# A change to a kernel

A Trainium2 kernel in Tile. Each change is traced through the code before it is run; then its result is given, and at the end why.

## The inputs

From the reference program:

~~~python
kernel_name = 'mk_adj_seq_d2_adj_512_3ed22e'
def setup_inputs(seed: int = 0):
    np.random.seed(seed)
    _w = jnp.asarray
    def _rec_inputs():
        import jax
        import jax.numpy as jnp
        _gk = jax.random.key(seed)
        x = 7.22e-05 + 1 * jax.random.normal(jax.random.fold_in(_gk, 1), (64, 256, 512), jnp.float32)
        _a = jax.random.bernoulli(jax.random.fold_in(_gk, 2), 0.03125, (64, 256, 256))
        _a = jnp.logical_or(_a, jnp.swapaxes(_a, -1, -2))
        _a = jnp.logical_or(_a, jnp.eye(256, dtype=bool))
        _af = _a.astype(jnp.float32)
        adj = _af
        return x, adj
    x, adj = _rec_inputs()
    def _L0_gnn_setup():
        import jax, jax.numpy as jnp
        import numpy as np
        BS, N, H = (8, 2048, 512)
        NEG_INF = -1000000000.0
        LEAKY_SLOPE = 0.01
        key = jax.random.key(seed)
        ks = jax.random.split(key, 8)
        feats = jax.random.normal(ks[0], (BS, N, H), dtype=jnp.float32)
        adj = jax.random.randint(ks[1], (BS, N, N), 0, 2).astype(jnp.float32)
        adj = jnp.maximum(adj, jnp.eye(N, dtype=jnp.float32)[None])
        s = 1.0 / np.sqrt(H)
        return {'feats': feats, 'adj_mat': adj, 'fc_w': jax.random.normal(ks[2], (H, H), dtype=jnp.float32) * s, 'fc_b': jax.random.normal(ks[3], (H,), dtype=jnp.float32) * s, 'q_w': jax.random.normal(ks[4], (1, H), dtype=jnp.float32) * s, 'q_b': jax.random.normal(ks[5], (1,), dtype=jnp.float32) * s, 'k_w': jax.random.normal(ks[6], (1, H), dtype=jnp.float32) * s, 'k_b': jax.random.normal(ks[7], (1,), dtype=jnp.float32) * s}
    _L0_gnn_all = _L0_gnn_setup()
    _L0_gnn_in = {k: v for k, v in _L0_gnn_all.items() if k in ('fc_w', 'fc_b', 'q_w', 'q_b', 'k_w', 'k_b', )}
    del _L0_gnn_all
    def _L1_gnn_setup():
        import jax, jax.numpy as jnp
        import numpy as np
        NUM_HEADS = 8
        EPS = 1e-09
        key = jax.random.key(seed)
        ks = jax.random.split(key, 8)
        B, N, D = (2, 2048, 512)
        s = 1.0 / np.sqrt(D)
        x = jax.random.normal(ks[0], (B, N, D), dtype=jnp.float32)
        adjacency = jax.random.uniform(ks[1], (B, N, N), dtype=jnp.float32)
        W_q = jax.random.normal(ks[2], (D, D), dtype=jnp.float32) * s
        W_k = jax.random.normal(ks[3], (D, D), dtype=jnp.float32) * s
        W_v = jax.random.normal(ks[4], (D, D), dtype=jnp.float32) * s
        b_q = jnp.zeros((D,), jnp.float32)
        b_k = jnp.zeros((D,), jnp.float32)
        b_v = jnp.zeros((D,), jnp.float32)
        w_g = jax.random.normal(ks[5], (2 * D,), dtype=jnp.float32) * (1.0 / np.sqrt(2 * D))
        b_g = jnp.zeros((), jnp.float32)
        return {'x': x, 'adjacency': adjacency, 'W_q': W_q, 'b_q': b_q, 'W_k': W_k, 'b_k': b_k, 'W_v': W_v, 'b_v': b_v, 'w_g': w_g, 'b_g': b_g}
    _L1_gnn_all = _L1_gnn_setup()
    _L1_gnn_in = {k: v for k, v in _L1_gnn_all.items() if k in ('W_q', 'b_q', 'W_k', 'b_k', 'W_v', 'b_v', 'w_g', 'b_g', )}
    del _L1_gnn_all
    return {
        "x": x,
        "adj": adj,
        "L0_gnn_fc_w": _L0_gnn_in["fc_w"],
        "L0_gnn_fc_b": _L0_gnn_in["fc_b"],
        "L0_gnn_q_w": _L0_gnn_in["q_w"],
        "L0_gnn_q_b": _L0_gnn_in["q_b"],
        "L0_gnn_k_w": _L0_gnn_in["k_w"],
        "L0_gnn_k_b": _L0_gnn_in["k_b"],
        "L1_gnn_W_q": _L1_gnn_in["W_q"],
        "L1_gnn_b_q": _L1_gnn_in["b_q"],
        "L1_gnn_W_k": _L1_gnn_in["W_k"],
        "L1_gnn_b_k": _L1_gnn_in["b_k"],
        "L1_gnn_W_v": _L1_gnn_in["W_v"],
        "L1_gnn_b_v": _L1_gnn_in["b_v"],
        "L1_gnn_w_g": _L1_gnn_in["w_g"],
        "L1_gnn_b_g": _L1_gnn_in["b_g"],
    }
~~~

## The kernel

This version passes the check below.

~~~python
from contextlib import ExitStack
import concourse.bass as bass
import concourse.tile as tile
from concourse import act_sets
from concourse import mybir
from concourse.bass import ts
from concourse.masks import make_identity
from concourse._compat import with_exitstack
F32 = mybir.dt.float32
I32 = mybir.dt.int32
AF = mybir.ActivationFunctionType
ALU = mybir.AluOpType
AX = mybir.AxisListType
ENGINES = {getattr(mybir.EngineType, e) for e in ("PE", "DVE", "Activation", "Pool", "SP")}
P = 128
LOWEST = -3.4028234663852886e38
R_LOW, R_HIGH = 1e-20, 1e25
@with_exitstack
def kernel_body(
    ctx: ExitStack,
    tc: tile.TileContext,
    x: bass.AP,
    adj: bass.AP,
    fc_w: bass.AP,
    fc_b: bass.AP,
    q_w: bass.AP,
    q_b: bass.AP,
    k_w: bass.AP,
    k_b: bass.AP,
    W_q: bass.AP,
    b_q: bass.AP,
    W_k: bass.AP,
    b_k: bass.AP,
    W_v: bass.AP,
    b_v: bass.AP,
    w_g: bass.AP,
    b_g: bass.AP,
    out: bass.AP,
):
    nc = tc.nc
    NB, N, D = x.shape
    NH = 8
    HD = D // NH
    B = 32
    RS = P // 4
    NC = D // P
    TPG = N // P
    GP = 2
    T = GP * TPG
    TOK = GP * N
    NG = NB // GP
    SCALE = 1.0 / HD**0.5
    HALF = D // 2
    xf = x.rearrange("b n d -> (b n) d")
    af = adj.rearrange("b n m -> (b n) m")
    of = out.rearrange("b n d -> (b n) d")
    const = ctx.enter_context(tc.tile_pool(name="const", bufs=1))
    both = [i for i, a in enumerate(act_sets.SETS) if a.name == "natural_log_exp_and_others"]
    nc.scalar.add_instruction(
        mybir.InstLoadActFuncSet(
            name=nc.get_next_instruction_name(), act_func_set_id=both[0], ins=[], outs=[]
        )
    )
    ident = const.tile([P, P], F32, tag="ident", name="ident")
    make_identity(nc, ident)
    eps = const.tile([P, 1], F32, tag="eps", name="eps")
    nc.gpsimd.memset(eps, 1e-9)
    def column(src, tag, pool=const, q=nc.sync):
        t = pool.tile([P, NC], F32, tag=tag, name=tag)
        q.dma_start(t, src.rearrange("(c p) -> p c", p=P))
        return t
    def row(src, tag, pool=const):
        n = src.shape[0]
        t = pool.tile([P, n], F32, tag=tag, name=tag)
        nc.sync.dma_start(t, src.unsqueeze(0).to_broadcast([P, n]))
        return t
    def weights(src, tag, pool):
        t = pool.tile([P, NC, D], F32, tag=tag, name=tag)
        nc.sync.dma_start(t, src.rearrange("(c p) d -> p c d", p=P))
        return t
    def transposed_weights(w, pool, psum, copy):
        t = pool.tile([P, NC, D], F32, tag="fcT", name="fcT")
        for hc in range(NC):
            pt = psum.tile([P, 512], F32, tag="bank", name=f"pfc_{hc}")
            for oc in range(NC):
                nc.tensor.transpose(pt[:, ts(oc, P)], w[:, oc, ts(hc, P)], ident)
            copy(t[:, hc, :], pt)
        return t
    wk_row = const.tile([P, D], F32, tag="wk_row", name="wk_row")
    wq_row = const.tile([P, D], F32, tag="wq_row", name="wq_row")
    kqc = const.tile([P, 1], F32, tag="kqc", name="kqc")
    recip0 = const.tile([P, NG, T], F32, tag="recip0", name="recip0")
    recip1 = const.tile([P, NG, GP, 2, N // B], F32, tag="recip1", name="recip1")
    def fast():
        main = ExitStack()
        with main:
            one = main.enter_context(tc.tile_pool(name="one", bufs=1))
            wts = main.enter_context(tc.tile_pool(name="wts", bufs=1))
            two = main.enter_context(tc.tile_pool(name="two", bufs=2))
            four = main.enter_context(tc.tile_pool(name="four", bufs=4))
            six = main.enter_context(tc.tile_pool(name="six", bufs=6))
            ps = main.enter_context(
                tc.tile_pool(name="ps", bufs=4, space=bass.MemoryType.PSUM)
            )
            psc = main.enter_context(
                tc.tile_pool(name="psc", bufs=2, space=bass.MemoryType.PSUM)
            )
            def bank(name):
                return ps.tile([P, 512], F32, tag="bank", name=name)
            def pair(name):
                return psc.tile([P, 2, 512], F32, tag="pair", name=name)
            dram = main.enter_context(
                tc.tile_pool(name="dram", bufs=2, space=bass.MemoryType.DRAM)
            )
            def load_adj(g):
                a_sb = one.tile([P, TPG, GP * N // B, B], F32, tag="adj", name=f"adj_{g}")
                src = af[ts(g, TOK), :].rearrange(
                    "(b r) (j q c) -> q r j b c", r=B, q=P // B, c=B
                )
                for q in range(P // B):
                    nc.sync.dma_start(a_sb[q * B : (q + 1) * B], src[q])
                return a_sb
            def load_x(g):
                x_sb = one.tile([P, T, D], F32, tag="x", name=f"x_{g}")
                nc.sync.dma_start(x_sb, xf[ts(g, TOK), :].rearrange("(t p) d -> p t d", p=P))
                return x_sb
            ones = const.tile([P, 2, RS], F32, tag="ones", name="ones")
            nc.gpsimd.memset(ones, 0.0)
            for n in range(2):
                nc.gpsimd.memset(ones[:, n, n : n + 1], 1.0)
            fc_nat = one.tile([P, T, D], F32, tag="xT", name="fc_nat")
            nc.scalar.dma_start(fc_nat, fc_w.rearrange("(c p) h -> p c h", p=P))
            qw_col = column(q_w.rearrange("a h -> (a h)"), "qw_col")
            kw_col = column(k_w.rearrange("a h -> (a h)"), "kw_col")
            fcb_col = column(fc_b, "fcb_col")
            qb = row(q_b, "qb")
            kb = row(k_b, "kb")
            x_0, adj_0 = load_x(0), load_adj(0)
            wq_sb = weights(W_q, "wq", wts)
            wk_sb = weights(W_k, "wk", wts)
            wv_sb = weights(W_v, "wv", wts)
            bq_col = column(b_q, "bq_col")
            bk_col = column(b_k, "bk_col")
            wgc_row = row(w_g[D : 2 * D], "wgc_row")
            bv_col = column(b_v, "bv_col")
            def row_of_x(col, dst, name):
                pw = bank(name)
                for oc in range(NC):
                    nc.tensor.matmul(
                        pw, lhsT=col[:, oc : oc + 1].to_broadcast([P, P]), rhs=fc_nat[:, oc, :],
                        start=(oc == 0), stop=(oc == NC - 1),
                    )
                nc.scalar.copy(dst, pw)
            def constant():
                pk = bank("pk")
                for n, col in enumerate((qw_col, kw_col)):
                    for oc in range(NC):
                        nc.tensor.matmul(
                            pk[:, 0:1], lhsT=col[:, oc : oc + 1].to_broadcast([P, P]),
                            rhs=fcb_col[:, oc : oc + 1],
                            start=(n == 0 and oc == 0), stop=(n == 1 and oc == NC - 1),
                        )
                nc.vector.scalar_tensor_tensor(kqc, pk[:, 0:1], qb, kb, ALU.add, ALU.add)
            def block(w, r, c):
                return w[:, 2 * r : 2 * r + 2, c * HALF : (c + 1) * HALF]
            def blocks_of_weights(w, name):
                a11, a12, a21, a22 = (block(w, f, o) for o, f in ((0, 0), (0, 1), (1, 0), (1, 1)))
                s = wts.tile([P, 3, 2, HALF], F32, tag=f"{name}_s", name=f"{name}_s")
                nc.vector.tensor_tensor(s[:, 1], a11, a21, ALU.subtract)
                nc.vector.tensor_tensor(a21, a21, a22, ALU.add)
                nc.vector.tensor_tensor(s[:, 0], a21, a11, ALU.subtract)
                nc.vector.tensor_tensor(s[:, 2], a12, s[:, 0], ALU.subtract)
                return {1: a11, 2: a12, 3: s[:, 2], 4: a22, 5: a21, 6: s[:, 0], 7: s[:, 1]}
            def blocks_of_tokens(xT, name):
                b11, b12, b21, b22 = (block(xT, f, k) for f, k in ((0, 0), (0, 1), (1, 0), (1, 1)))
                s = one.tile([P, 4, 2, N], F32, tag="tb", name=name)
                sums = ((b12, b11), (b22, s[:, 0]), (b22, b12), (b21, s[:, 1]))
                def issue(n):
                    nc.vector.tensor_tensor(s[:, n], *sums[n], ALU.subtract)
                return {1: b11, 2: b21, 3: b22, 4: s[:, 3], 5: s[:, 0], 6: s[:, 1], 7: s[:, 2]}, issue
            class Product:
                def __init__(self, name, a, b, out, rows, bias=None):
                    self.name, self.a, self.b, self.out = name, a, b, out
                    self.rows, self.bias = rows, bias
                def add(self, n, dst, start):
                    l, r = (self.b[n], self.a[n]) if self.rows else (self.a[n], self.b[n])
                    for m in range(2):
                        for k in range(2):
                            nc.tensor.matmul(
                                dst[:, m, :], lhsT=l[:, k, ts(m, P)], rhs=r[:, k, :],
                                start=(start and m == 0 and k == 0), stop=(m == 1 and k == 1),
                                skip_group_check=True,
                            )
                def fresh(self, n):
                    dst = bank(f"{self.name}_{n}").rearrange("p (m k) -> p m k", m=2)
                    self.add(n, dst, True)
                    return dst
                def read(self, dst, src, o):
                    if self.bias is None:
                        nc.scalar.copy(dst, src)
                        return
                    for m in range(2):
                        nc.scalar.activation(
                            dst[:, m], src[:, m], AF.Identity,
                            bias=self.bias[:, 2 * o + m : 2 * o + m + 1],
                        )
                def keep(self, src, o, n):
                    s = four.tile([P, 2, HALF], F32, tag="s", name=f"{self.name}_s{n}")
                    self.read(s, src, o)
                    return s
                def sum(self, o, k, src, s):
                    nc.vector.tensor_tensor(self.out(o, k), src, s, ALU.add)
                def p1(self):
                    self.r = self.fresh(1)
                def keep_1(self):
                    self.s1 = self.keep(self.r, 0, 1)
                def p2(self):
                    self.r1 = self.fresh(2)
                def sum_00(self):
                    self.sum(0, 0, self.r1, self.s1)
                def p6(self):
                    self.add(6, self.r, False)
                    self.s2 = self.keep(self.r, 1, 2)
                def p7(self):
                    self.r2 = self.fresh(7)
                def p5(self):
                    self.add(5, self.r, False)
                    self.s4 = self.keep(self.r, 1, 4)
                def sum_11(self):
                    self.sum(1, 1, self.r2, self.s4)
                def p3(self):
                    self.add(3, self.r, False)
                    self.read(self.out(0, 1), self.r, 0)
                def p4(self):
                    self.add(4, self.r2, False)
                def sum_10(self):
                    self.sum(1, 0, self.r2, self.s2)
            class Mixed(Product):
                def __init__(self, name, a, b, out, to, r):
                    super().__init__(name, a, b, out, True)
                    self.to, self.recip = to, r
                def keep(self, src, o, n):
                    k = n // 4
                    s = four.tile([P, 2, HALF], F32, tag="s", name=f"{self.name}_s{n}")
                    for m in range(2):
                        nc.scalar.mul(s[:, m], src[:, m], self.recip[:, TPG * k + m : TPG * k + m + 1])
                    nc.gpsimd.tensor_tensor(s, s, self.out(o, k), ALU.add)
                    return s
                def sum(self, o, k, src, s):
                    dst = self.to(o, k)
                    for m in range(2):
                        nc.vector.scalar_tensor_tensor(
                            dst[:, m], src[:, m], self.recip[:, TPG * k + m : TPG * k + m + 1],
                            s[:, m], ALU.mult, ALU.add,
                        )
                def p3(self):
                    self.add(3, self.r, False)
                def sum_01(self):
                    self.sum(0, 1, self.r, self.out(0, 1))
            def dot_rows(src, w_row, init, dst, name):
                junk = one.tile([P, D], F32, tag="junk", name=name)
                nc.vector.tensor_tensor_reduce(
                    out=junk, in0=src, in1=w_row, scale=1.0, scalar=init,
                    op0=ALU.mult, op1=ALU.add, accum_out=dst,
                )
            class Group:
                def __init__(self, g):
                    self.g = g
                    self.kq = two.tile([P, 2, T], F32, tag="kq", name=f"kq_{g}")
                def load_adj(self):
                    self.a = load_adj(self.g)
                def load_x(self):
                    self.x = load_x(self.g)
                def dot_k(self, t):
                    dot_rows(
                        self.x[:, t, :], wk_row, kqc, self.kq[:, 0, t : t + 1], f"jk_{self.g}_{t}"
                    )
                def dot_q(self, t):
                    dot_rows(
                        self.x[:, t, :], wq_row, 0.0, self.kq[:, 1, t : t + 1], f"jq_{self.g}_{t}"
                    )
                def adjt(self):
                    g = self.g
                    self.am = two.tile([P, TPG, GP, N], F32, tag="am", name=f"am_{g}")
                    self.e0 = one.tile([P, TPG, GP, N], F32, tag="e0", name=f"e0_{g}")
                    flat = "p j g i -> p (j g i)"
                    am, e0 = self.am.rearrange(flat), self.e0.rearrange(flat)
                    nc.vector.transpose(am, self.a.rearrange("p j b c -> p (j b c)"))
                    nc.vector.tensor_scalar(e0, am, 1.0, 1e9, ALU.subtract, ALU.mult)
                def add_eps(self):
                    am = self.am.rearrange("p j g i -> p (j g i)")
                    nc.scalar.activation(am, am, AF.Identity, bias=eps)
                def queries(self):
                    pt = bank(f"qrow_{self.g}")
                    for t in range(T):
                        nc.tensor.transpose(
                            pt[:, ts(t, P)], self.kq[:, 1, t : t + 1].to_broadcast([P, P]),
                            ident,
                        )
                    self.qrow = one.tile([P, P, T], F32, tag="qrow", name=f"qrow_{self.g}")
                    nc.scalar.copy(self.qrow.rearrange("p n t -> p t n"), pt.rearrange("p (t n) -> p t n", t=T))
                def spread(self):
                    q = dram.tile([TOK], F32, tag="q", name=f"q_{self.g}")
                    nc.sync.dma_start(q.rearrange("(p t) -> p t", p=P), self.kq[:, 1, :])
                    self.qrow = one.tile([P, P, T], F32, tag="qrow", name=f"qrow_{self.g}")
                    nc.sync.dma_start(
                        self.qrow.rearrange("p n t -> p (n t)"),
                        q.unsqueeze(0).to_broadcast([P, TOK]),
                    )
                def weights(self, jc):
                    e = self.e0[:, jc].rearrange("p g i -> p (g i)")
                    for gr in range(GP):
                        t = gr * TPG + jc
                        eg = self.e0[:, jc, gr].rearrange("p (t n) -> p t n", t=TPG)
                        nc.vector.scalar_tensor_tensor(
                            eg, self.qrow[:, :, ts(gr, TPG)].rearrange("p n t -> p t n"),
                            self.kq[:, 0, t : t + 1], eg, ALU.add, ALU.add,
                        )
                    nc.vector.scalar_tensor_tensor(e, e, 0.01, e, ALU.mult, ALU.max)
                    nc.scalar.activation(e, e, AF.Exp)
                def sums(self):
                    sm = bank(f"sm0_{self.g}")[:, 0:P]
                    for jc in range(TPG):
                        for t in range(T):
                            gr, ic = divmod(t, TPG)
                            nc.tensor.matmul(
                                sm[ts(t, RS), :], lhsT=ones[:, 0, :], rhs=self.e0[:, jc, gr, ts(ic, P)],
                                start=(jc == 0), stop=(jc == TPG - 1), tile_position=(0, t * RS),
                            )
                    self.sms = one.tile([P, P], F32, tag="sms", name=f"sms_{self.g}")
                    nc.scalar.copy(self.sms, sm)
                def recip(self):
                    pt = bank(f"rc_{self.g}")[:, 0:P]
                    nc.tensor.transpose(pt, self.sms, ident)
                    nc.vector.reciprocal(
                        recip0[:, self.g, :], pt.rearrange("p (t r) -> p t r", t=T)[:, :, 0]
                    )
                def mix(self, c):
                    g = self.g
                    if c == 0:
                        def of_tokens(src):
                            return lambda o, k: src[
                                :, TPG * k : TPG * (k + 1), o * HALF : (o + 1) * HALF
                            ]
                        self.yT = one.tile([P, NC, TOK], F32, tag="xT", name=f"yT_{g}")
                        self.x1 = one.tile([P, T, D], F32, tag="x1", name=f"x1_{g}")
                        b, self.ysum = blocks_of_tokens(self.yT, f"tb_{g}")
                        self.pf = Mixed(
                            f"pf_{g}", a_w["fc"], b, of_tokens(self.x), of_tokens(self.x1), recip0[:, g, :]
                        )
                    y = bank(f"y_{g}_{c}")
                    for gr in range(GP):
                        for j in range(TPG):
                            nc.tensor.matmul(
                                y[:, ts(gr, N)], lhsT=self.x[:, gr * TPG + j, ts(c, P)],
                                rhs=self.e0[:, j, gr, :],
                                start=(gr == 0 and j == 0), stop=(gr == GP - 1 and j == TPG - 1),
                                skip_group_check=True,
                            )
                    nc.scalar.copy(self.yT[:, c, :], y)
                def x1t(self, t):
                    g = self.g
                    if not hasattr(self, "x1T"):
                        def to(dst):
                            return lambda o, k: block(dst, o, k)
                        def to_v(o, k):
                            return self.v[:, TPG * k : TPG * (k + 1), o * HALF : (o + 1) * HALF]
                        self.x1T = one.tile([P, NC, TOK], F32, tag="xT", name=f"x1T_{g}")
                        self.c = two.tile([P, T], F32, tag="c", name=f"c_{g}")
                        self.qT = one.tile([P, NC, TOK], F32, tag="qT", name=f"qT_{g}")
                        self.kT = one.tile([P, NC, TOK], F32, tag="kT", name=f"kT_{g}")
                        self.v = one.tile([P, T, D], F32, tag="v", name=f"v_{g}")
                        b, self.xsum = blocks_of_tokens(self.x1T, f"t1b_{g}")
                        self.pv = Product(f"pv_{g}", a_w["v"], b, to_v, True)
                        self.pq = Product(f"pq_{g}", a_w["q"], b, to(self.qT), False, bq_col)
                        self.pk = Product(f"pk_{g}", a_w["k"], b, to(self.kT), False, bk_col)
                    pt = bank(f"x1Tp_{g}_{t}")
                    for c in range(NC):
                        nc.tensor.transpose(pt[:, ts(c, P)], self.x1[:, t, ts(c, P)], ident)
                    for c in range(NC):
                        nc.scalar.activation(
                            self.x1T[:, c, ts(t, P)], pt[:, ts(c, P)], AF.Identity,
                            bias=fcb_col[:, c : c + 1],
                        )
                def keys(self, t):
                    dot_rows(
                        self.x1[:, t, :], wgc_row, 0.0, self.c[:, t : t + 1], f"jc_{self.g}_{t}"
                    )
                def residual(self, gr):
                    self.xv = one.tile([P, NC, N], F32, tag="oTs", name=f"xv_{self.g}_{gr}")
                    for c in range(NC):
                        nc.scalar.activation(
                            self.xv[:, c], self.x1T[:, c, ts(gr, N)], AF.Identity,
                            bias=bv_col[:, c : c + 1],
                        )
                def turn_residual(self, gr):
                    if gr == 0:
                        self.xb = {}
                    self.xb[gr] = two.tile([P, NC * N], F32, tag="xb", name=f"xb_{self.g}_{gr}")
                    nc.vector.transpose(self.xb[gr], self.xv.rearrange("p c i -> p (c i)"))
                def scores(self, u):
                    g, (gr, hg) = self.g, divmod(u, 2)
                    if u == 0:
                        self.e, self.esum, self.oTs, self.sms1 = {}, {}, {}, {}
                    for jc in range(TPG):
                        t = gr * TPG + jc
                        sc = pair(f"sc_{g}_{u}_{jc}").rearrange("p a (b i) -> p a b i", b=2)
                        for pr in range(2):
                            for par in range(2):
                                rows = slice(par * HD, (par + 1) * HD)
                                nc.tensor.matmul(
                                    sc[:, par, pr, :],
                                    lhsT=self.kT[rows, 2 * hg + pr, ts(t, P)],
                                    rhs=self.qT[rows, 2 * hg + pr, ts(gr, N)],
                                    start=True,
                                    stop=True,
                                )
                        e = six.tile([P, 2, 2, N], F32, tag="e", name=f"e_{g}_{u}_{jc}")
                        nc.scalar.activation(e, sc, AF.Exp, bias=self.c[:, t : t + 1], scale=SCALE)
                        self.e[u, jc] = e
                def factor(self, u, jc):
                    ef = self.e[u, jc].rearrange("p a b i -> p (a b) i")
                    nc.vector.tensor_tensor(
                        ef, ef,
                        self.am[:, jc, u // 2, :].unsqueeze(1).to_broadcast([P, 4, N]), ALU.mult,
                    )
                def both(self, u):
                    self.esum[u] = two.tile([P, 2, 2, N], F32, tag="es", name=f"es_{self.g}_{u}")
                    nc.vector.tensor_tensor(self.esum[u], self.e[u, 0], self.e[u, 1], ALU.add)
                def attend(self, gr):
                    g = self.g
                    self.oTs[gr] = one.tile([P, 2, 512], F32, tag="oTs", name=f"oTs_{g}_{gr}")
                    for hg in range(2):
                        po = bank(f"oT_{g}_{gr}_{hg}")
                        oT = po.rearrange("p (r i) -> p r i", r=2)
                        for pr in range(2):
                            for jc in range(TPG):
                                for par in range(2):
                                    h = 4 * hg + 2 * pr + par
                                    nc.tensor.matmul(
                                        oT[par * HD : (par + 1) * HD, pr, :],
                                        lhsT=self.v[:, gr * TPG + jc, ts(h, HD)],
                                        rhs=self.e[2 * gr + hg, jc][:, par, pr, :],
                                        start=(jc == 0),
                                        stop=(jc == TPG - 1),
                                    )
                        nc.scalar.copy(self.oTs[gr][:, hg, :], po)
                    sm = bank(f"sm_{g}_{gr}")[:, 0:N]
                    for hg in range(2):
                        for n in range(4):
                            nc.tensor.matmul(
                                sm[ts(n, RS), :], lhsT=ones[:, hg, :],
                                rhs=self.esum[2 * gr + hg][:, n // 2, n % 2, :],
                                start=(hg == 0), stop=(hg == 1), tile_position=(0, n * RS),
                                skip_group_check=True,
                            )
                    self.sms1[gr] = one.tile([P, N], F32, tag="sms1", name=f"sms1_{g}_{gr}")
                    nc.scalar.copy(self.sms1[gr], sm)
                def turn(self, gr):
                    g = self.g
                    self.osb = two.tile([P, NC * N], F32, tag="osb", name=f"osb_{g}_{gr}")
                    nc.vector.transpose(self.osb, self.oTs[gr].rearrange("p a i -> p (a i)"))
                    self.st = one.tile([P, N], F32, tag="st", name=f"st_{g}_{gr}")
                    nc.vector.transpose(self.st, self.sms1[gr])
                def divide(self, gr):
                    g, nb = self.g, N // B
                    rc = recip1[:, g, gr]
                    nc.vector.reciprocal(rc, self.st.rearrange("p (b c) -> p c b", c=B)[:, 0:2, :])
                    rs = two.tile([P, 2, 2, nb], F32, tag="rs", name=f"rs_{g}_{gr}")
                    nc.vector.tensor_copy(rs, rc.unsqueeze(2).to_broadcast([P, 2, 2, nb]))
                    for q in range(4):
                        m = q ^ 1
                        nc.vector.tensor_copy(
                            rs[q * B : (q + 1) * B, :, m % 2, :], rc[m * B : (m + 1) * B]
                        )
                    blocks = self.osb.rearrange("p (m c) -> p m c", c=B)
                    nc.vector.tensor_tensor(
                        blocks, blocks,
                        rs.rearrange("p a n b -> p (a n b)").unsqueeze(2).to_broadcast(
                            [P, NC * nb, B]
                        ), ALU.mult,
                    )
                def complete(self, gr):
                    nc.vector.tensor_tensor(self.osb, self.osb, self.xb[gr], ALU.add)
                def store(self, gr):
                    dst = of[ts(self.g * GP + gr, N), :].rearrange(
                        "(b r) (n q c) -> q r n b c", r=B, q=P // B, c=B
                    )
                    src = self.osb.rearrange("p (n b c) -> p n b c", n=NC, c=B)
                    for q in range(P // B):
                        nc.sync.dma_start(dst[q], src[q * B : (q + 1) * B])
            def in_range(lo, hi, name):
                n0, n1 = (hi - lo) * T, (hi - lo) * T * NH
                ok = two.tile([P, n0 + n1], F32, tag="es", name=f"ok_{name}")
                for src, a, b in ((recip0[:, lo:hi].rearrange("p g t -> p (g t)"), 0, n0),
                                  (recip1[:, lo:hi].rearrange("p g a h b -> p (g a h b)"), n0, n0 + n1)):
                    nc.vector.tensor_scalar(ok[:, a:b], src, R_LOW, None, ALU.is_ge)
                    nc.vector.scalar_tensor_tensor(
                        ok[:, a:b], src, R_HIGH, ok[:, a:b], ALU.is_le, ALU.mult
                    )
                okp = const.tile([P, 1], F32, tag=f"okp_{name}", name=f"okp_{name}")
                nc.vector.tensor_reduce(okp, ok, AX.X, ALU.min)
                return okp
            def step(a, f, n):
                def of(group):
                    def issue(pieces):
                        for piece in pieces.split():
                            name, *args = piece.split(":")
                            if group is None:
                                continue
                            target = group
                            if "." in name:
                                part, name = name.split(".")
                                target = getattr(group, part)
                            getattr(target, name)(*map(int, args))
                    return issue
                A, F, X = of(a), of(f), of(n)
                X("load_adj")
                A("pv.sum_11 scores:0 pv.p3 pv.p4 factor:0:0 factor:0:1 pv.sum_10 both:0")
                A("scores:1")
                F("mix:0 mix:1")
                A("factor:1:0 factor:1:1 both:1")
                F("ysum:0 mix:2 mix:3")
                A("scores:2 attend:0")
                F("sums ysum:1 ysum:2 ysum:3")
                A("factor:2:0 factor:2:1 turn:0")
                F("pf.p1 recip pf.keep_1 pf.p2 pf.p6")
                A("both:2")
                F("pf.sum_00 pf.p7 pf.p5")
                A("divide:0 complete:0 scores:3")
                F("pf.sum_11 pf.p3")
                A("factor:3:0")
                F("pf.sum_01 pf.p4 pf.sum_10")
                A("factor:3:1 both:3")
                X("load_x")
                A("store:0")
                if a is None:
                    a_w["v"] = blocks_of_weights(wv_sb, "v")
                F("x1t:2 x1t:3 x1t:0 x1t:1")
                A("attend:1")
                F("xsum:0 xsum:1 xsum:2 xsum:3 keys:2 keys:3 keys:0 keys:1")
                F("pq.p1 pq.keep_1 pq.p2 pq.sum_00 pq.p6 pq.p7")
                X("dot_q:0 dot_q:1 dot_q:2 dot_q:3 spread")
                A("turn:1")
                F("pq.p5 pk.p1 pk.keep_1 pq.sum_11")
                A("divide:1 complete:1 store:1")
                F("pq.p3 pq.p4 pq.sum_10")
                X("adjt")
                F("pk.p2 pk.p6 pk.sum_00 pk.p7 pk.p5 residual:0")
                X("dot_k:0 dot_k:1 dot_k:2 dot_k:3")
                F("pk.sum_11 turn_residual:0 pv.p1 pv.keep_1 pk.p3 residual:1 pk.p4 pk.sum_10")
                F("turn_residual:1")
                X("add_eps")
                F("pv.p2 pv.p6 pv.sum_00 pv.p7 pv.p5")
                X("weights:0 weights:1")
            def last_step(a):
                def A(pieces):
                    for piece in pieces.split():
                        name, *args = piece.split(":")
                        target = a
                        if "." in name:
                            part, name = name.split(".")
                            target = getattr(a, part)
                        getattr(target, name)(*map(int, args))
                A("pv.sum_11 scores:0 pv.p3 pv.p4 factor:0:0 factor:0:1 pv.sum_10 scores:1")
                A("both:0 factor:1:0 factor:1:1 both:1 scores:2 factor:2:0 factor:2:1 both:2")
                A("attend:0 scores:3 turn:0 factor:3:0 factor:3:1 both:3")
                A("attend:1 divide:0 complete:0 store:0 turn:1 divide:1 complete:1 store:1")
            with tc.manual_schedule(engines=ENGINES):
                f = Group(0)
                f.x, f.a = x_0, adj_0
                row_of_x(qw_col, wq_row, "pq_row")
                for t in range(T):
                    f.dot_q(t)
                f.adjt()
                f.add_eps()
                row_of_x(kw_col, wk_row, "pk_row")
                constant()
                for t in range(T):
                    f.dot_k(t)
                fcT = transposed_weights(fc_nat, wts, ps, nc.scalar.copy)
                f.queries()
                f.weights(0)
                f.weights(1)
                a, a_w = None, {}
                for name, wt in (("fc", fcT), ("q", wq_sb), ("k", wk_sb)):
                    a_w[name] = blocks_of_weights(wt, name)
                for g in range(NG):
                    n = Group(g + 1) if g + 1 < NG else None
                    step(a, f, n)
                    a, f = f, n
                    if g == NG - 2:
                        ok_0 = in_range(0, NG - 4, "0")
                last_step(a)
            okp = in_range(NG - 4, NG, "1")
            nc.vector.tensor_tensor(okp, okp, ok_0, ALU.min)
            pk = bank("pok")
            nc.tensor.transpose(pk[0:1, 0:P], okp, ident)
            oks = one.tile([1, 2], F32, tag="oks", name="oks")
            nc.vector.tensor_reduce(oks[:, 0:1], pk[0:1, 0:P], AX.X, ALU.min)
            nc.vector.tensor_copy(flag, oks[:, 0:1])
    def general(pool):
        w = dict(
            fcb_row=row(fc_b, "fcb_row", pool), bv_row=row(b_v, "bv_row", pool),
            wga_row=row(w_g[0:D], "wga_row", pool), wgc_row=row(w_g[D : 2 * D], "gwgc_row", pool),
            bg=row(b_g, "bg", pool), bq_col=column(b_q, "gbq_col", pool),
            bk_col=column(b_k, "gbk_col", pool),
        )
        w["wv_sb"] = weights(W_v, "gwv", pool)
        w["wq_sb"] = weights(W_q, "gwq", pool)
        w["wk_sb"] = weights(W_k, "gwk", pool)
        fc_nat = weights(fc_w, "gfc", pool)
        with tc.tile_pool(name="gwps", bufs=2, space=bass.MemoryType.PSUM) as wps:
            fcT = transposed_weights(fc_nat, pool, wps, nc.vector.tensor_copy)
        with tc.For_i(0, NG, 1) as g, ExitStack() as stack:
            one = stack.enter_context(tc.tile_pool(name="gone", bufs=1))
            ps = stack.enter_context(
                tc.tile_pool(name="gps", bufs=4, space=bass.MemoryType.PSUM)
            )
            def bank(name):
                return ps.tile([P, 512], F32, tag="gbank", name=name)
            def tile_of(shape, name):
                return one.tile([P, *shape], F32, tag=name, name=name)
            tok = bass.ds(g * TOK, TOK)
            x_sb = tile_of([T, D], "gx")
            nc.sync.dma_start(x_sb, xf[tok, :].rearrange("(t p) d -> p t d", p=P))
            a_sb = tile_of([T, N], "ga")
            nc.sync.dma_start(a_sb, af[tok, :].rearrange("(t p) m -> p t m", p=P))
            def transposed(src, name):
                dst = tile_of([NC, TOK], name)
                for c in range(NC):
                    pt = bank(f"{name}p{c}")
                    for t in range(T):
                        nc.tensor.transpose(pt[:, ts(t, P)], src[:, t, ts(c, P)], ident)
                    nc.vector.tensor_copy(dst[:, c, :], pt)
                return dst
            def product(dst, lhsT, rhs):
                for c in range(NC):
                    nc.tensor.matmul(
                        dst, lhsT=lhsT(c), rhs=rhs(c), start=(c == 0), stop=(c == NC - 1)
                    )
            def dots(src, w_row, init, name):
                dst = tile_of([T], name)
                for t in range(T):
                    junk = tile_of([D], "gjunk")
                    nc.vector.tensor_tensor_reduce(
                        out=junk, in0=src[:, t, :], in1=w_row, scale=1.0, scalar=init,
                        op0=ALU.mult, op1=ALU.add, accum_out=dst[:, t : t + 1],
                    )
                return dst
            def as_row(col, name):
                pt = bank(f"{name}p")
                for t in range(T):
                    nc.tensor.transpose(
                        pt[:, ts(t, P)], col[:, t : t + 1].to_broadcast([P, P]), ident
                    )
                dst = tile_of([TOK], name)
                nc.vector.tensor_copy(dst, pt)
                return dst
            def softmax(e, sums):
                mx = tile_of([1], "gmx")
                nc.vector.tensor_reduce(mx, e, AX.X, ALU.max, negate=True)
                nc.scalar.activation(e, e, AF.Exp, bias=mx, accum_out=sums)
            xT = transposed(x_sb, "gxT")
            kcol = dots(x_sb, wk_row, kqc, "gk")
            qcol = dots(x_sb, wq_row, 0.0, "gq")
            krow = as_row(kcol, "gkr")
            fpg = tile_of([T, D], "gfp")
            e0 = tile_of([T, N], "ge0")
            sm = tile_of([T], "gsm")
            neg = tile_of([T, N], "gneg")
            nc.vector.tensor_scalar(neg, a_sb, 1.0, 1e9, ALU.subtract, ALU.mult)
            for t in range(T):
                pf = bank(f"gpf{t}")
                product(pf, lambda c: xT[:, c, ts(t, P)], lambda c: fcT[:, c, :])
                nc.vector.tensor_tensor(fpg[:, t, :], pf, w["fcb_row"], ALU.add)
                e = e0[:, t, :]
                nc.vector.scalar_tensor_tensor(
                    e, krow[:, ts(t // TPG, N)], qcol[:, t : t + 1], neg[:, t, :],
                    ALU.add, ALU.add,
                )
                nc.vector.scalar_tensor_tensor(e, e, 0.01, e, ALU.mult, ALU.max)
                softmax(e, sm[:, t : t + 1])
            nc.vector.reciprocal(sm, sm)
            e0T = tile_of([TPG, TOK], "ge0T")
            for j in range(TPG):
                pt = bank(f"gpe{j}")
                for t in range(T):
                    nc.tensor.transpose(pt[:, ts(t, P)], e0[:, t, ts(j, P)], ident)
                nc.vector.tensor_copy(e0T[:, j, :], pt)
            x1 = tile_of([T, D], "gx1")
            for t in range(T):
                po = bank(f"gpo{t}")
                for j in range(TPG):
                    nc.tensor.matmul(
                        po, lhsT=e0T[:, j, ts(t, P)], rhs=fpg[:, (t // TPG) * TPG + j, :],
                        start=(j == 0), stop=(j == TPG - 1),
                    )
                nc.vector.scalar_tensor_tensor(
                    x1[:, t, :], po, sm[:, t : t + 1], x_sb[:, t, :], ALU.mult, ALU.add
                )
            x1T = transposed(x1, "gx1T")
            acol = dots(x1, w["wga_row"], w["bg"], "gac")
            ccol = dots(x1, w["wgc_row"], 0.0, "gcc")
            crow = as_row(ccol, "gcr")
            bm = tile_of([T, N], "gbm")
            nc.scalar.activation(bm, a_sb, AF.Ln, bias=eps)
            for t in range(T):
                nc.vector.scalar_tensor_tensor(
                    bm[:, t, :], crow[:, ts(t // TPG, N)], acol[:, t : t + 1], bm[:, t, :],
                    ALU.add, ALU.add,
                )
            qT = tile_of([NC, TOK], "gqT")
            kT = tile_of([NC, TOK], "gkT")
            for dst, wt, b, s in (
                (qT, w["wq_sb"], w["bq_col"], SCALE), (kT, w["wk_sb"], w["bk_col"], 1.0)
            ):
                for dc in range(NC):
                    pp = bank(f"gpp{dc}")
                    product(pp, lambda c: wt[:, c, ts(dc, P)], lambda c: x1T[:, c, :])
                    nc.vector.tensor_scalar(
                        dst[:, dc, :], pp, b[:, dc : dc + 1], s, ALU.add, ALU.mult
                    )
            v = tile_of([T, D], "gv")
            for t in range(T):
                pp = bank(f"gpv{t}")
                product(pp, lambda c: x1T[:, c, ts(t, P)], lambda c: w["wv_sb"][:, c, :])
                nc.vector.tensor_tensor(v[:, t, :], pp, w["bv_row"], ALU.add)
            og = tile_of([T, D], "gog")
            for t in range(T):
                j0 = (t // TPG) * TPG
                for h in range(NH):
                    rows = slice((h % 2) * HD, (h % 2 + 1) * HD)
                    sc = bank(f"gsc{t}_{h}")
                    nc.tensor.matmul(
                        sc[:, 0:N], lhsT=qT[rows, h // 2, ts(t, P)],
                        rhs=kT[rows, h // 2, j0 * P : j0 * P + N], start=True, stop=True,
                    )
                    e = tile_of([N], "ge")
                    nc.vector.tensor_tensor(e, sc[:, 0:N], bm[:, t, :], ALU.add)
                    s1 = tile_of([1], "gs1")
                    softmax(e, s1)
                    nc.vector.reciprocal(s1, s1)
                    pt = bank(f"get{t}_{h}")
                    for j in range(TPG):
                        nc.tensor.transpose(pt[:, ts(j, P)], e[:, ts(j, P)], ident)
                    eT = tile_of([N], "geT")
                    nc.vector.tensor_copy(eT, pt[:, 0:N])
                    o = bank(f"go{t}_{h}")
                    for j in range(TPG):
                        nc.tensor.matmul(
                            o[:, 0:HD], lhsT=eT[:, ts(j, P)], rhs=v[:, j0 + j, ts(h, HD)],
                            start=(j == 0), stop=(j == TPG - 1),
                        )
                    nc.vector.scalar_tensor_tensor(
                        og[:, t, ts(h, HD)], o[:, 0:HD], s1, x1[:, t, ts(h, HD)],
                        ALU.mult, ALU.add,
                    )
            nc.sync.dma_start(of[tok, :].rearrange("(t p) d -> p t d", p=P), og)
    flag = const.tile([1, 1], I32, tag="flag", name="flag")
    fast()
    fine = nc.values_load(flag[0:1, 0:1], min_val=0, max_val=1,
                          skip_runtime_bounds_check_because="it is a product of comparisons")
    with tc.If(fine == 0):
        with tc.tile_pool(name="gw", bufs=1) as pool:
            general(pool)
_INS = [
    "x", "adj",
    "L0_gnn_fc_w", "L0_gnn_fc_b", "L0_gnn_q_w", "L0_gnn_q_b", "L0_gnn_k_w", "L0_gnn_k_b",
    "L1_gnn_W_q", "L1_gnn_b_q", "L1_gnn_W_k", "L1_gnn_b_k", "L1_gnn_W_v", "L1_gnn_b_v",
    "L1_gnn_w_g", "L1_gnn_b_g",
]
_OUTS = [((64, 256, 512), "float32")]
def kernel(**inputs):
    import numpy as _np
    import concourse.bacc as _bacc
    import concourse.tile as _tile
    from concourse import mybir as _mybir
    from concourse.bass_utils import run_bass_kernel_spmd as _run
    nc = _bacc.Bacc("TRN2", target_bir_lowering=False, num_devices=1)
    arrays, args = {}, []
    for name in _INS:
        a = _np.ascontiguousarray(inputs[name])
        if a.ndim == 0:
            a = a.reshape(1)
        arrays[f"in_{name}_dram"] = a
        args.append(nc.dram_tensor(f"in_{name}_dram", a.shape, _mybir.dt.from_np(a.dtype), kind="ExternalInput").ap())
    for i, (shape, dtype) in enumerate(_OUTS):
        dt = _mybir.dt.from_np(_np.dtype(dtype))
        args.append(nc.dram_tensor(f"out_{i}_dram", shape, dt, kind="ExternalOutput").ap())
    with _tile.TileContext(nc) as tc:
        kernel_body(tc, *args)
    r = _run(nc, [arrays], core_ids=[0])
    got = tuple(r.results[0][f"out_{i}_dram"] for i in range(len(_OUTS)))
    return got[0]
~~~

## The check

Each version is built for the chip and then run in the instruction-level simulator with its race detector on. The run must end, and the outputs must be finite and agree with the reference within bounds. A version can fail by a data race, a semaphore race, a deadlock, NaN or inf, wrong values, a read of memory that it has not written, or a refusal by the build. The simulator fills memory that was never written with NaN and refuses most reads of bytes that still belong to an earlier tile. Tile gives a tile its slot at its first write; tiles of one tag take their slots in the order in which the code first writes them, while other ready work may be reordered; a deadlock over slots is found when the kernel is built. The race detector takes semaphore waits and drains, with what follows from them, as order. Queue order serves between TensorE's matmuls and transposes, except in the row-tile case below; on another engine it does not order a compute instruction's write after an earlier compute instruction's read, whatever the distance. It also counts as data races, when nothing orders them, two engines on one PSUM bank and 32-partition quadrant, reads included; two matmuls from different row tiles of one tiling mode into one bank and quadrant; and two Pool instructions in which different Q7 cores both read or both write the same 16 partitions, the cores being counted from each operand's start partition. A wait on an engine's compute instruction covers its earlier compute instructions. Most reads of SBUF or PSUM bytes last written under another tensor's name are refused, padding included.

## Change 1, to the kernel above

~~~diff
--- before.py
+++ after.py
@@ -415,7 +415,12 @@
                                     start=True,
                                     stop=True,
                                 )
-                        e = six.tile([P, 2, 2, N], F32, tag="e", name=f"e_{g}_{u}_{jc}")
+                        if g == NG - 1 and u == 3:
+                            if jc == 0:
+                                last = one.tile([P, 2, 2, 2, N], F32, tag="x", name="e_last")
+                            e = last[:, jc]
+                        else:
+                            e = six.tile([P, 2, 2, N], F32, tag="e", name=f"e_{g}_{u}_{jc}")
                         nc.scalar.activation(e, sc, AF.Exp, bias=self.c[:, t : t + 1], scale=SCALE)
                         self.e[u, jc] = e
                 def factor(self, u, jc):
@@ -425,7 +430,12 @@
                         self.am[:, jc, u // 2, :].unsqueeze(1).to_broadcast([P, 4, N]), ALU.mult,
                     )
                 def both(self, u):
-                    self.esum[u] = two.tile([P, 2, 2, N], F32, tag="es", name=f"es_{self.g}_{u}")
+                    if self.g == NG - 1 and u > 1:
+                        if u == 2:
+                            self.es_last = one.tile([P, 2, 2, 2, N], F32, tag="x1", name="es_last")
+                        self.esum[u] = self.es_last[:, u - 2]
+                    else:
+                        self.esum[u] = two.tile([P, 2, 2, N], F32, tag="es", name=f"es_{self.g}_{u}")
                     nc.vector.tensor_tensor(self.esum[u], self.e[u, 0], self.e[u, 1], ALU.add)
                 def attend(self, gr):
                     g = self.g
@@ -445,6 +455,8 @@
                                         stop=(jc == TPG - 1),
                                     )
                         nc.scalar.copy(self.oTs[gr][:, hg, :], po)
+                def sums_1(self, gr):
+                    g = self.g
                     sm = bank(f"sm_{g}_{gr}")[:, 0:N]
                     for hg in range(2):
                         for n in range(4):
@@ -462,7 +474,7 @@
                     nc.vector.transpose(self.osb, self.oTs[gr].rearrange("p a i -> p (a i)"))
                     self.st = one.tile([P, N], F32, tag="st", name=f"st_{g}_{gr}")
                     nc.vector.transpose(self.st, self.sms1[gr])
-                def divide(self, gr):
+                def reciprocals(self, gr):
                     g, nb = self.g, N // B
                     rc = recip1[:, g, gr]
                     nc.vector.reciprocal(rc, self.st.rearrange("p (b c) -> p c b", c=B)[:, 0:2, :])
@@ -473,6 +485,10 @@
                         nc.vector.tensor_copy(
                             rs[q * B : (q + 1) * B, :, m % 2, :], rc[m * B : (m + 1) * B]
                         )
+                    return rs
+                def divide(self, gr):
+                    nb = N // B
+                    rs = self.reciprocals(gr)
                     blocks = self.osb.rearrange("p (m c) -> p m c", c=B)
                     nc.vector.tensor_tensor(
                         blocks, blocks,
@@ -482,6 +498,32 @@
                     )
                 def complete(self, gr):
                     nc.vector.tensor_tensor(self.osb, self.osb, self.xb[gr], ALU.add)
+                def finish(self, gr):
+                    g, nb = self.g, N // B
+                    self.st = one.tile([P, N], F32, tag="st", name=f"st_{g}_{gr}")
+                    nc.vector.transpose(self.st, self.sms1[gr])
+                    rs = self.reciprocals(gr)
+                    self.osb = two.tile([P, NC * N], F32, tag="osb", name=f"osb_{g}_{gr}")
+                    dst = of[ts(g * GP + gr, N), :].rearrange(
+                        "(b r) (n q c) -> q r n b c", r=B, q=P // B, c=B
+                    )
+                    for hg in range(2):
+                        o = self.osb[:, ts(hg, 512)]
+                        blocks = o.rearrange("p (m c) -> p m c", c=B)
+                        nc.vector.transpose(o, self.oTs[gr][:, hg, :])
+                        nc.vector.tensor_tensor(
+                            blocks, blocks,
+                            rs[:, hg].rearrange("p n b -> p (n b)").unsqueeze(2).to_broadcast(
+                                [P, 2 * nb, B]
+                            ), ALU.mult,
+                        )
+                        nc.vector.tensor_tensor(o, o, self.xb[gr][:, ts(hg, 512)], ALU.add)
+                        src = o.rearrange("p (n b c) -> p n b c", n=2, c=B)
+                        for n in range(2):
+                            for q in range(P // B):
+                                (nc.sync, nc.scalar)[q % 2].dma_start(
+                                    dst[q][:, 2 * hg + n], src[q * B : (q + 1) * B, n]
+                                )
                 def store(self, gr):
                     dst = of[ts(self.g * GP + gr, N), :].rearrange(
                         "(b r) (n q c) -> q r n b c", r=B, q=P // B, c=B
@@ -521,7 +563,7 @@
                 F("mix:0 mix:1")
                 A("factor:1:0 factor:1:1 both:1")
                 F("ysum:0 mix:2 mix:3")
-                A("scores:2 attend:0")
+                A("scores:2 attend:0 sums_1:0")
                 F("sums ysum:1 ysum:2 ysum:3")
                 A("factor:2:0 factor:2:1 turn:0")
                 F("pf.p1 recip pf.keep_1 pf.p2 pf.p6")
@@ -537,7 +579,7 @@
                 if a is None:
                     a_w["v"] = blocks_of_weights(wv_sb, "v")
                 F("x1t:2 x1t:3 x1t:0 x1t:1")
-                A("attend:1")
+                A("attend:1 sums_1:1")
                 F("xsum:0 xsum:1 xsum:2 xsum:3 keys:2 keys:3 keys:0 keys:1")
                 F("pq.p1 pq.keep_1 pq.p2 pq.sum_00 pq.p6 pq.p7")
                 X("dot_q:0 dot_q:1 dot_q:2 dot_q:3 spread")
@@ -550,22 +592,16 @@
                 X("dot_k:0 dot_k:1 dot_k:2 dot_k:3")
                 F("pk.sum_11 turn_residual:0 pv.p1 pv.keep_1 pk.p3 residual:1 pk.p4 pk.sum_10")
                 F("turn_residual:1")
+                if n is None:
+                    F("pv.p2 scores:0 pv.p6 pv.sum_00 factor:0:0 factor:0:1 scores:1 both:0 pv.p7")
+                    F("factor:1:0 factor:1:1 scores:2 both:1 pv.p5 pv.sum_11 factor:2:0 factor:2:1")
+                    F("scores:3 both:2 pv.p3 pv.p4 factor:3:0 pv.sum_10 factor:3:1 both:3")
+                    F("attend:0 sums_1:0 turn:0 divide:0 complete:0 store:0 sums_1:1 attend:1")
+                    F("finish:1")
+                    return
                 X("add_eps")
                 F("pv.p2 pv.p6 pv.sum_00 pv.p7 pv.p5")
                 X("weights:0 weights:1")
-            def last_step(a):
-                def A(pieces):
-                    for piece in pieces.split():
-                        name, *args = piece.split(":")
-                        target = a
-                        if "." in name:
-                            part, name = name.split(".")
-                            target = getattr(a, part)
-                        getattr(target, name)(*map(int, args))
-                A("pv.sum_11 scores:0 pv.p3 pv.p4 factor:0:0 factor:0:1 pv.sum_10 scores:1")
-                A("both:0 factor:1:0 factor:1:1 both:1 scores:2 factor:2:0 factor:2:1 both:2")
-                A("attend:0 scores:3 turn:0 factor:3:0 factor:3:1 both:3")
-                A("attend:1 divide:0 complete:0 store:0 turn:1 divide:1 complete:1 store:1")
             with tc.manual_schedule(engines=ENGINES):
                 f = Group(0)
                 f.x, f.a = x_0, adj_0
@@ -591,7 +627,6 @@
                     a, f = f, n
                     if g == NG - 2:
                         ok_0 = in_range(0, NG - 4, "0")
-                last_step(a)
             okp = in_range(NG - 4, NG, "1")
             nc.vector.tensor_tensor(okp, okp, ok_0, ALU.min)
             pk = bank("pok")
~~~

### Trace

1. The hunks in order.
 - `scores`: for g = 31 and u = 3 the exp output goes to `e_last`, tag "x" of pool `one`, instead of tag "e".
 - `both`: for g = 31 and u = 2, 3 the sums go to `es_last`, tag "x1".
 - `attend` loses the `sm` part, which becomes `sums_1`.
 - `divide` gives its first half to `reciprocals`.
 - New `finish`: per-half turn, scale, add and 16 stores on the SP and ACT queues.
 - `step`: `sums_1:0` and `sums_1:1` follow the attends. A tail with `return` is added for `n is None`.
 - `last_step` and its call go.

2. Sizes. NB = 64 and GP = 2 give NG = 32; T = 4, D = 512, N = 256. `x` and `x1` are 4·512·4 = 8192 bytes per partition; `e_last` and `es_last` are 2·2·2·256·4 = 8192 bytes. The shared slots do not grow, and no other tag is added.

3. Does `e_last` take the "x" slot while `x_31` is still wanted? Accessors of `x_31`: `dot_q` and `dot_k` in the step with f = 30, then `mix` (PE), `pf.keep` (Pool, `self.out(o, k)`) and `pf.sum_01` (DVE, in place of `s`), all in the step with f = 31 ahead of `x1t`. `X("load_x")` does nothing when the group is None, so no `x_32` queues for the slot. The first write of `e_last` is the exp of `scores:3`, which Tile makes wait for those three engines. None of them waits on that exp. Closed.

4. `es_last` in the "x1" slot: `x1_31` is written by `pf.sum` and read by `x1t` transposes and `keys`. Both precede `both:2`. `es_last` is created at u = 2 and kept on self, so u = 3 finds it. Each half [P, 2, 2, 256] is written whole by `tensor_tensor` before `sums_1:1` reads `[:, n // 2, n % 2, :]`. For `e_last`, `last` is bound at jc = 0 and used at jc = 1 of the same call; each jc slice is written whole by the exp before `factor`. No old-name bytes are read.

5. Can tag "e" with six slots lock up, since `attend:0` now follows `scores:3`? Group 31 allocates u = 0, 1, 2 with two each: six tiles. Its u = 3 pair sits in `e_last`. The earlier holders of the six slots are group 30's tiles, whose last reader is `attend:1` of group 30, earlier in the same step. So the six fill without needing `attend:0`. Had u = 3 used the tag, its exp would have stood in front of its own release; the branch removes that.

6. Tag "es", two slots: group 31 uses u = 0 and u = 1 only. The previous holders, es_30_2 and es_30_3, end at `sums_1:1` of group 30. Es_31_0 and es_31_1 are read by `sums_1:0`; then `ok_1` follows after the schedule. `both:2` and `both:3` precede `sums_1:0` but use the "x1" slot. No circle.

7. The tail's pieces. For pv: p1 and keep_1 came earlier; then p2, p6, sum_00, p7, p5, sum_11, p3, p4, sum_10. p5 adds to r before p3, and p4 adds to r2 only after sum_11 read it: the same dependence order as in the removed code. All four scores, all eight factors and all four boths appear once. `scores:0` reads qT and kT, finished by `pq.sum_10` and `pk.sum_10` before it. v is complete at `pv.sum_10`, before `attend:0`. `add_eps` and `weights` for group 31 ran in the step where it was n.

8. PSUM. Tag "bank" has four slots; pv holds r, r1 and r2 at most, while scores use the two "pair" slots. Total 4 + 2·2 = 8 banks. Does a scores matmul between p1 and p6 spoil r's partial sum? The Trainium skill's PSUM page says a first matmul clears bits in its own bank and quadrants only; scores write other banks, so r still accumulates in p6. In scores, par picks both the row half and the bank, so different row tiles never meet in one bank. `sums_1` keeps hg outer and four disjoint quadrants n·32 by column tiles. Nothing new shares a bank.

9. Single-slot tags in the tail. "oTs": xv_31_1 is read by `turn_residual:1`; oTs_31_0 is read by `turn:0`; oTs_31_1 is first written in `attend:1`, after `turn:0`. "sms1": sms1_31_0 is read in `turn:0`, then `sums_1:1` writes the next. "st": read by `reciprocals` in `divide:0`, then written anew in `finish`. "osb" and "rs" have two slots. `self.e` and `self.sms1` dicts are set at u = 0. All allocations come after their predecessor's readers in program order.

10. `finish` numerically. `oTs[gr][:, hg, :]` is [128, 512], the half of the flat (a i) operand of the old transpose. DVE transposes 32×32 blocks independently, as the Trainium skill's VectorE page states, so two halves give the same blocks. rs is [P, 2, 2, 8] with axes hg, pr, b; osb columns run hg·512 + pr·256 + i. `rs[:, hg]` flattened is 16 wide, broadcast over 32: matches blocks [P, 16, 32]. `xb[gr][:, ts(hg, 512)]` matches likewise. Operands all start at partition 0 and are SBUF fp32, legal on DVE.

11. Stores. dst[q] is [32, 4, 8, 32]; index 2·hg + n gives [32, 8, 32] with n in 0..1 and hg in 0..1, covering 0, 1, 2, 3. The source is o viewed as [128, 2, 8, 32], rows q·32 to q·32 + 31, index n: [32, 8, 32]. Sixteen disjoint pieces cover gr = 1 once. Each reads its half after the add, a dependence Tile tracks; hg = 1 writes the other columns. SP and ACT queues may both issue plain DMAs.

12. Names: `divide` keeps nb and no longer uses g; `finish` uses outer `of`, since step's local `of` is not in its scope. `recip1[:, 31, 1]` is written by `reciprocals` in `finish` before `in_range(28, 32)`.

13. Weighing: the riskiest access is the exp into `e_last` on the "x" slot together with six live "e" tiles. It is closed by `scores:3` coming after every reader of `x_31`, and by the absent `load_x`. Every other place checked also closes, so the forecast is that it goes through the check.

Verdict before the run: it passes the check (chance of passing: 90 in 100).

### Result

The version passed the check.

## Why change 1 passed

A near version deadlocked:

~~~text
DeadlockException: Deadlock detected!
Tile es_31_2_16281 (needed by I-16282, InstTensorTensor from kernel.py::434) is waiting for a slot of tag 'es' of pool 'two' (bufs=2); all of that tag's slots are held by es_31_0_16234, es_31_1_16257.
If the tiles on a line above must be live at the same time, raise bufs= for their tag or give some of them another tag.
  line 820, in kernel: with _tile.TileContext(nc) as tc:
~~~

From that version to this one:

~~~diff
--- before.py
+++ after.py
@@ -431,5 +431,10 @@
                     )
                 def both(self, u):
-                    self.esum[u] = two.tile([P, 2, 2, N], F32, tag="es", name=f"es_{self.g}_{u}")
+                    if self.g == NG - 1 and u > 1:
+                        if u == 2:
+                            self.es_last = one.tile([P, 2, 2, 2, N], F32, tag="x1", name="es_last")
+                        self.esum[u] = self.es_last[:, u - 2]
+                    else:
+                        self.esum[u] = two.tile([P, 2, 2, N], F32, tag="es", name=f"es_{self.g}_{u}")
                     nc.vector.tensor_tensor(self.esum[u], self.e[u, 0], self.e[u, 1], ALU.add)
                 def attend(self, gr):
@@ -515,8 +520,9 @@
                         nc.vector.tensor_tensor(o, o, self.xb[gr][:, ts(hg, 512)], ALU.add)
                         src = o.rearrange("p (n b c) -> p n b c", n=2, c=B)
-                        for q in range(P // B):
-                            (nc.sync, nc.scalar)[q % 2].dma_start(
-                                dst[q][:, 2 * hg : 2 * hg + 2], src[q * B : (q + 1) * B]
-                            )
+                        for n in range(2):
+                            for q in range(P // B):
+                                (nc.sync, nc.scalar)[q % 2].dma_start(
+                                    dst[q][:, 2 * hg + n], src[q * B : (q + 1) * B, n]
+                                )
                 def store(self, gr):
                     dst = of[ts(self.g * GP + gr, N), :].rearrange(
~~~

The easiest place to break is tag "es" of pool `two`, with `bufs=2`. The new tail issues all four `both` pieces before `sums_1:0`, the first reader of `esum` for group 31. `F("scores:3 both:2 ...")` therefore needs a third sum tile while es_31_0 and es_31_1 are both still unread.

The near version shows this: es_31_2, needed by I-16282, an InstTensorTensor, waits for a slot "held by es_31_0_16234, es_31_1_16257". That instruction is the add in `both`. The message does not print the other side of the circle. Likely it is this: `sums_1:0` stands behind `attend:0`, which reads `self.v`; its second half for gr = 0 comes from `pv.sum_10`, written behind `both:2` on VectorE.

The line that prevents it is `self.es_last = one.tile([P, 2, 2, 2, N], F32, tag="x1", name="es_last")`. Group 31's last two sums share that tile, so "es" holds only u = 0 and u = 1. The "x1" slot is free by then, because x1_31's readers, `x1t` and `keys`, come earlier in the same step.

The rule, two live tiles for a tag of two slots, comes from the code and the message. The `e_last` branch treats tag "e" alike; a run without it is not run.

On a chip. No chip run of this version is shown, and a pass in the simulator leaves that open.

The trace in hindsight. Step 6 decided it: group 31 uses "es" for u = 0 and u = 1 only, and `both:2` and `both:3` precede `sums_1:0`. Step 4 adds that x1_31's readers come before `both:2`. Step 13 ranks the `e_last` write as riskiest; the near run instead points to "es", which the trace had closed.

Step 10 is false in "Operands all start at partition 0": the copies that fill rs, `rs[q * B : (q + 1) * B, :, m % 2, :], rc[m * B : (m + 1) * B]`, start at 0, 32, 64 and 96. Each has one SBUF input, so the conclusion stands.

The pass settles, for the simulator, that both reused slots are free in time and the outputs agree. The circle over "e" that step 5 describes is not run.

To carry over. When a reordered tail moves the readers of a tag's tiles behind more first writes, count the tiles live before the first of them has had its last reader against `bufs`. For any tile moved to another tag, check that the old holder's last reader comes earlier.
